# A change to a kernel

A Trainium2 kernel in Tile for eight cores. Each change is traced through the code before it is run; then its result is given, and at the end why.

## The inputs

From the reference program:

~~~python
kernel_name = 'mk_decoder_preln_d1_seqx_r4_aa447e'
~~~

The reference program's inputs, by name, type and shape, before any split over the cores:

~~~text
x: bfloat16 [2, 512, 512]
ctx_2048: bfloat16 [2, 1024, 512]
mask_BxSxS2_ff0: bfloat16 [2, 512, 1024]
L0_attn_wq: bfloat16 [512, 2048]
L0_attn_bq: bfloat16 [2048]
L0_attn_wkv: bfloat16 [512, 1024]
L0_attn_bkv: bfloat16 [1024]
L0_attn_wo: bfloat16 [2048, 512]
L0_xattn_wq: bfloat16 [512, 512]
L0_xattn_bq: bfloat16 [512]
L0_xattn_wk: bfloat16 [512, 512]
L0_xattn_bk: bfloat16 [512]
L0_xattn_wv: bfloat16 [512, 512]
L0_xattn_bv: bfloat16 [512]
L0_xattn_wo: bfloat16 [512, 512]
L0_xattn_bo: bfloat16 [512]
L0_ffn_w_gate: bfloat16 [2048, 512]
L0_ffn_w_up: bfloat16 [2048, 512]
L0_ffn_w_down: bfloat16 [512, 2048]
L0_ffn_ln_weight: bfloat16 [2048]
~~~

## The kernel

This version passes the check below.

~~~python
import numpy as np
import ml_dtypes
from concourse import mybir
import concourse.bass as bass
AF = mybir.ActivationFunctionType
AX = mybir.AxisListType
OP = mybir.AluOpType
BF = mybir.dt.bfloat16
F32 = mybir.dt.float32
F16 = mybir.dt.float16
U16 = mybir.dt.uint16
ALL8 = ("core_a", "core_b", "hbm")
GRP = ("core_a", "core_b")
MAGIC = 12582912.0
BIG = 1.0e30
HMAGIC = 1536.0
def input_shard_spec():
    return {
        "x": ("hbm", None, None),
        "ctx_2048": ("hbm", None, None),
        "mask_BxSxS2_ff0": (None, ALL8, None),
        "L0_attn_wq": (None, GRP),
        "L0_attn_bq": (GRP,),
        "L0_attn_wkv": (None, GRP),
        "L0_attn_bkv": (GRP,),
        "L0_xattn_wq": (ALL8, None),
        "L0_xattn_wk": (GRP, None),
        "L0_xattn_bk": (GRP,),
        "L0_xattn_wv": (GRP, None),
        "L0_xattn_bv": (GRP,),
        "L0_xattn_wo": (ALL8, None),
        "L0_ffn_w_gate": (ALL8, None),
        "L0_ffn_w_up": (ALL8, None),
        "L0_ffn_w_down": (None, ALL8),
    }
def _constants():
    d, t = 128, 512
    pos = np.arange(t, dtype=np.float32)[:, None]
    i = np.arange(0, d, 2, dtype=np.float32)
    ang = pos * np.exp(-(np.log(np.float32(10000.0)) * i / d))
    pe = np.zeros((t, d), np.float32)
    pe[:, 0::2] = np.sin(ang)
    pe[:, 1::2] = np.cos(ang)
    ident = np.eye(128, dtype=np.float32)
    q = np.arange(128)[:, None]
    k = np.arange(128)[None, :]
    causal = np.where(k <= q, 0.0, BIG)
    return np.concatenate([ident, causal, pe.T], axis=1).astype(ml_dtypes.bfloat16)
def kernel(tc, ins, outs):
    nc = tc.nc
    E = mybir.EngineType
    V, S, G, T = nc.vector, nc.scalar, nc.gpsimd, nc.tensor
    rg = [list(range(8))]
    cdram = nc.inline_tensor(_constants(), name="kconst")
    with tc.sbuf_pool(name="cst", bufs=1) as cp, tc.sbuf_pool(name="wrk", bufs=2) as wp, \
         tc.psum_pool(name="ps", bufs=1) as pp:
        def bank(tag, shape, dt=F32, bufs=None):
            return pp.tile(shape, dt, tag=tag, name=tag, bufs=bufs)
        def keep_clock(n, p=None):
            p = bank("O", [128, 512], F32, 1) if p is None else p
            for i in range(n):
                T.matmul(p[:], ones[:, 0:128], ones[:], start=True, stop=True)
        def mm_bank():
            return bank("S", [128, 512], F32, 3)
        SP, AQ = nc.sync, nc.scalar
        xt = cp.tile([128, 4, 512], BF, name="xt", tag="xt")
        xr = ins["x"][0].rearrange("(i p) e -> p i e", p=128)
        for i in range(4):
            (SP if i % 2 == 0 else AQ).dma_start(out=xt[:, i, :], in_=xr[:, i, :])
        cst = cp.tile([128, 768], BF, name="cst")
        SP.dma_start(out=cst[:, 0:128], in_=cdram[:, 0:128])
        ident = cst[:, 0:128]
        causal = cst[:, 128:256]
        peT = cst[:, 256:768]
        wkv = cp.tile([128, 4, 256], BF, name="wkv", tag="wkv")
        SP.dma_start(out=wkv[:], in_=ins["L0_attn_wkv"][:, :].rearrange("(c p) n -> p c n", p=128))
        wq = cp.tile([128, 4, 512], BF, name="wq", tag="wq")
        AQ.dma_start(out=wq[:], in_=ins["L0_attn_wq"][:, :].rearrange("(c p) n -> p c n", p=128))
        bqk_b = cp.tile([128, 8], BF, name="bqk_b")
        SP.dma_start(out=bqk_b[:, 0:4], in_=ins["L0_attn_bq"][:].rearrange("(h d) -> d h", d=128))
        SP.dma_start(out=bqk_b[:, 4:5], in_=ins["L0_attn_bkv"][0:128].rearrange("(d o) -> d o", o=1))
        SP.dma_start(out=bqk_b[:, 5:6], in_=ins["L0_attn_bkv"][128:256].rearrange("(d o) -> d o", o=1))
        SP.dma_start(out=cst[:, 128:768], in_=cdram[:, 128:768])
        bv_b = cp.tile([128, 128], BF, name="bv_b")
        G.memset(bv_b[:], 0.0)
        SP.dma_start(out=bv_b[0:1, :], in_=ins["L0_xattn_bv"][:].rearrange("(o d) -> o d", o=1))
        bk2_b = cp.tile([128, 2], BF, name="bk2_b")
        V.memset(bk2_b[:], 0.0)
        for rr in range(2):
            V.memset(bk2_b[64 * rr + 32:64 * rr + 33, :], 1.0)
            SP.dma_start(out=bk2_b[64 * rr:64 * rr + 32, :], in_=ins["L0_xattn_bk"][:].rearrange("(a r d) -> r d a", a=2, r=2)[rr])
        wkvx = cp.tile([128, 2, 512], BF, name="wkvx", tag="wkvx")
        SP.dma_start(out=wkvx[:, 0, :], in_=ins["L0_xattn_wk"][:, :])
        SP.dma_start(out=wkvx[:, 1, :], in_=ins["L0_xattn_wv"][:, :])
        ctx = cp.tile([128, 8, 512], BF, name="ctx", tag="ctx")
        SP.dma_start(out=ctx[:], in_=ins["ctx_2048"][0].rearrange("(i p) e -> p i e", p=128))
        wx = cp.tile([128, 512], BF, name="wx", tag="wx")
        SP.dma_start(out=wx[0:64, :], in_=ins["L0_xattn_wq"][:, :])
        SP.dma_start(out=wx[64:128, :], in_=ins["L0_xattn_wo"][:, :])
        xbq = cp.tile([128, 512], BF, name="xbq")
        G.memset(xbq[:], 0.0)
        SP.dma_start(out=xbq[0:1, :], in_=ins["L0_xattn_bq"][:].rearrange("(o d) -> o d", o=1))
        wff = cp.tile([128, 3, 1024], BF, name="wff")
        SP.dma_start(out=wff[:, 0, :].rearrange("p (a h) -> p a h", a=2), in_=ins["L0_ffn_w_gate"][:, :].rearrange("(a p) h -> p a h", p=128))
        SP.dma_start(out=wff[:, 1, :].rearrange("p (a h) -> p a h", a=2), in_=ins["L0_ffn_w_up"][:, :].rearrange("(a p) h -> p a h", p=128))
        SP.dma_start(out=wff[:, 2, :].rearrange("p (a h) -> p a h", a=4), in_=ins["L0_ffn_w_down"][:, :].rearrange("(a p) h -> p a h", p=128))
        x3g = cp.tile([128, 8, 512], BF, name="x3g", tag="x3")
        x3 = x3g[0:64]
        xg = x3g[64:128]
        SP.dma_start(out=x3, in_=ins["x"][0].rearrange("(s p) e -> p s e", p=64))
        maskq = cp.tile([128, 1024], BF, name="maskq")
        SP.dma_start(out=maskq[:], in_=ins["mask_BxSxS2_ff0"][:, :, :].rearrange("b q k -> (b q) k"))
        onef = cp.tile([128, 4], F32, name="onef")
        V.memset(onef[:], 1.0)
        ones = cp.tile([128, 512], BF, name="ones")
        V.memset(ones[:], 1.0)
        v_aug = cp.tile([128, 4, 128], BF, name="v_aug")
        ident16 = cp.tile([128, 128], F16, name="ident16")
        nhalf = cp.tile([128, 4], F32, name="nhalf")
        V.memset(nhalf[:], -0.5)
        phalf = cp.tile([128, 1], F32, name="phalf")
        V.memset(phalf[:], 0.5)
        warm = cp.tile([128, 4], F32, name="warm")
        G.tensor_tensor(out=warm[:, 0:1], in0=onef[:, 0:1], in1=nhalf[:, 0:1], op=OP.pow)
        ISQ = float(np.float32(1.0 / np.sqrt(32)))
        def later_constants():
            t = {}
            for name, shape, dt, val in (("wkT", [128, 4, 4, 64], BF, 0.0), ("vx", [128, 8, 4, 33], BF, 1.0), ("ab", [128, 4], F32, 0.0),
                                         ("onesf", [128, 128], F32, 1.0), ("mneg2", [128, 8, 128], BF, 0.0), ("magic", [128, 1], F32, HMAGIC), ("nmagic", [128, 1], F32, -HMAGIC), ("m192", [128, 1], F32, 192.0),
                                         *((f"qx{rr}{pr}", [128, 4, 128], BF, 0.0) for rr in range(2) for pr in range(2))):
                t[name] = cp.tile(shape, dt, name=name, tag=name)
                G.memset(t[name][:], val)
            qx = [[t[f"qx{rr}{pr}"] for pr in range(2)] for rr in range(2)]
            return [t[n] for n in ("wkT", "vx", "ab", "onesf", "mneg2", "magic", "nmagic", "m192")] + [qx]
        bqk = cp.tile([128, 8], F32, name="bqk")
        ISQ = float(np.float32(1.0 / np.sqrt(32)))
        bk2 = cp.tile([128, 2], F32, name="bk2")
        kg = cp.tile([128, 8, 2, 1024], BF, name="kg", tag="kg")
        unit = cp.tile([128, 1], F32, name="unit")
        V.memset(unit[:], 0.0)
        for rr in range(2):
            V.memset(unit[64 * rr + 32:64 * rr + 33, :].bitcast(BF), 1.0)
        kgf = kg[:].rearrange("p r a f -> p (r a f)").bitcast(F32)
        vg = cp.tile([128, 8, 8 * 132], BF, name="vg", tag="vg")
        xwg = cp.tile([128, 8, 8, 64], BF, name="xwg")
        sg = cp.tile([128, 8, 4], F32, name="sg")
        wfg = cp.tile([128, 8, 2, 1024], BF, name="wfg")
        og = [cp.tile([128, 2, 8, 64] if n == 0 else [128, 8, 64], BF, name=f"og{n}") for n in range(3)]
        shared = [xg, kg[:], vg[:], xwg[:], sg[:], *(o[:] for o in og)]
        with tc.collective(replica_groups=rg, shared_outs=shared, sems=len(shared)) as cc:
            sems = list(cc.sems)
            def ordered(fn, *a, **k):
                with tc.manual_schedule(engines={E.Pool}):
                    return fn(*a, **k)
            def gather(dst, src, pat="R p f -> S p R f"):
                s = sems.pop(0)
                pairs = list(zip(dst, src)) if isinstance(dst, list) else [(dst, src)]
                inc = sum(ordered(cc.remote_dma_broadcast_einops, d, f, remote_sem=s, repeat=pat) for d, f in pairs)
                cc.wait_inc(s, inc, acquire=[d for d, _ in pairs])
            def scatter(dst, src, pat):
                s = sems.pop(0)
                inc = ordered(cc.remote_dma_broadcast_einops, dst, src, remote_sem=s, rearrange=pat)
                cc.wait_inc(s, inc, acquire=[dst])
            early = tc.manual_schedule(engines={E.PE, E.DVE, E.Activation})
            early.__enter__()
            mv = cp.tile([128, 4, 2], F32, name="mv")
            sts, ves, rss = [], [], []
            def ln_stats(i):
                sts.append(wp.tile([128, 6], F32, tag="bn", name="bn"))
                V.bn_stats(out=sts[i][:], in_=xt[:, i, :])
            def ln_rstd(i):
                V.bn_aggr(out=mv[:, i, :], in_=sts[i][:])
                ves.append(wp.tile([128, 1], F32, tag="ve", name="ve", bufs=4))
                V.tensor_scalar(out=ves[i][:], in0=mv[:, i, 1:2], scalar1=1e-5, scalar2=None, op0=OP.add)
                rss.append(wp.tile([128, 1], F32, tag="rs", name="rs", bufs=4))
                G.tensor_tensor(out=rss[i][:], in0=ves[i][:], in1=nhalf[:, 0:1], op=OP.pow)
            xn = cp.tile([128, 4, 512], BF, name="xn", tag="xn")
            for i in range(4):
                ln_stats(i)
                if i:
                    ln_rstd(i - 1)
            ln_rstd(3)
            for i in range(4):
                V.tensor_scalar(out=xn[:, i, :], in0=xt[:, i, :], scalar1=mv[:, i, 0:1], scalar2=rss[i][:], op0=OP.subtract, op1=OP.mult)
            wkT, vx, ab, onesf, mneg2, magic, nmagic, m192, qx = later_constants()
            for rr in range(2):
                rows = slice(64 * rr + 32, 64 * rr + 64)
                G.tensor_copy(out=kgf[rows], in_=unit[rows].broadcast_to([32, 8192]))
            keep_clock(14)
            xnT = cp.tile([128, 4, 512], BF, name="xnT", tag="xnT")
            pa = [mm_bank()[:].bitcast(BF) for a in range(2)]
            for i in range(4):
                for c in range(4):
                    T.transpose(pa[c // 2][:, (c % 2) * 512 + i * 128:(c % 2) * 512 + (i + 1) * 128], xn[:, i, c * 128:(c + 1) * 128], ident)
            for c in range(4):
                (S.copy if c // 2 else V.tensor_copy)(out=xnT[:, c, :], in_=pa[c // 2][:, (c % 2) * 512:(c % 2 + 1) * 512])
            V.tensor_scalar(out=bqk[:, 0:4], in0=bqk_b[:, 0:4], scalar1=-float(np.float32(1.0 / np.sqrt(128.0))), scalar2=None, op0=OP.mult)
            V.tensor_copy(out=bqk[:, 4:6], in_=bqk_b[:, 4:6])
            V.tensor_copy(out=ident16[:], in_=ident)
            kT = cp.tile([128, 512], BF, name="kT")
            qT = cp.tile([128, 4, 512], BF, name="qT", tag="qT")
            SC = float(np.float32(1.0 / np.sqrt(128.0)))
            def proj(dst, w, bias, on_act, is_q):
                p = mm_bank()
                for c in range(4):
                    T.matmul(p[:], w(c), xnT[:, c, :], start=c == 0, stop=c == 3 and not is_q)
                if is_q:
                    T.matmul(p[:], ident, peT, start=False, stop=True)
                def evacuate():
                    if on_act:
                        S.activation(out=dst, in_=p[:], func=AF.Identity, bias=bias, scale=-SC)
                    elif is_q:
                        V.tensor_scalar(out=dst, in0=p[:], scalar1=-SC, scalar2=bias, op0=OP.mult, op1=OP.add)
                    else:
                        V.scalar_tensor_tensor(out=dst, in0=p[:], scalar=bias, in1=peT, op0=OP.add, op1=OP.add)
                return evacuate
            proj(kT[:], lambda c: wkv[:, c, 0:128], bqk[:, 4:5], False, False)()
            def q_head(h):
                return proj(qT[:, h, :], lambda c: wq[:, c, h * 128:(h + 1) * 128], bqk[:, h:h + 1], h != 1, True)
            q_head(0)()
            q_head(1)()
            qs = cp.tile([128, 4], F32, name="qs")
            wxq = cp.tile([128, 512], BF, name="wxq", tag="wxq")
            wxT = cp.tile([128, 512], BF, name="wxT")
            wvT = cp.tile([128, 4, 128], BF, name="wvT")
            ctxT = cp.tile([128, 4, 1024], BF, name="ctxT", tag="ctxT")
            kx = cp.tile([128, 2, 1024], BF, name="kx", tag="kx")
            wxt = {}
            def tr8(blocks, dst, eng):
                p = mm_bank()[:].bitcast(BF)
                for n, b in enumerate(blocks):
                    T.transpose(p[:, n * 128:(n + 1) * 128], b, ident)
                eng(out=dst, in_=p[:, 0:128 * len(blocks)])
            def v_self():
                p = mm_bank()
                for i in range(4):
                    for c in range(4):
                        T.matmul(p[:, i * 128:(i + 1) * 128], xnT[:, c, i * 128:(i + 1) * 128], wkv[:, c, 128:256], start=c == 0, stop=c == 3)
                S.copy(out=v_aug[:].rearrange("p i d -> p (i d)"), in_=p[:])
            def wx_scale():
                V.tensor_reduce(out=qs[:, 0:1], in_=wx[:], axis=AX.X, op=OP.max, apply_absolute_value=True)
                V.tensor_scalar(out=qs[:, 1:2], in0=qs[:, 0:1], scalar1=1.0 / 127.0, scalar2=1e-8, op0=OP.mult, op1=OP.max)
                V.reciprocal(out=qs[:, 2:3], in_=qs[:, 1:2])
            def wx_quant():
                wt = wp.tile([128, 512], F32, name="wt", tag="qt", bufs=2)
                V.tensor_scalar(out=wt[:], in0=wx[:], scalar1=qs[:, 2:3], scalar2=MAGIC, op0=OP.mult, op1=OP.add)
                V.tensor_scalar(out=wxq[:], in0=wt[:], scalar1=MAGIC, scalar2=qs[:, 1:2], op0=OP.subtract, op1=OP.mult)
            def wx_trans():
                tr8([wxq[:, c * 128:(c + 1) * 128] for c in range(4)], wxT[:], S.copy)
                gather(xwg[:], wxT[:].rearrange("p (a o) -> p a o", a=8), "R p a o -> S p a R o")
            def w_trans():
                p = mm_bank()[:].bitcast(BF)
                for n in range(8):
                    T.transpose(p[:, n * 128:(n + 1) * 128], wkvx[:, n // 4, (n % 4) * 128:(n % 4 + 1) * 128], ident)
                S.copy(out=wkT[:, :, :, 0:32], in_=p[:, 0:512].rearrange("p (c h d) -> p c h d", c=4, h=4))
                S.copy(out=wvT[:].rearrange("p c o -> p (c o)"), in_=p[:, 512:1024])
            def ctx_trans(c):
                tr8([ctx[:, i, c * 128:(c + 1) * 128] for i in range(8)], ctxT[:, c, :], S.copy if c % 2 else V.tensor_copy)
            def abs_sum(n):
                V.tensor_reduce(out=ab[:, n:n + 1], in_=wff[:, n, :], axis=AX.X, op=OP.add, apply_absolute_value=True)
            def k_proj(pr, half):
                p = mm_bank()
                for c in range(4):
                    T.matmul(p[:], wkT[:, c, 2 * pr:2 * pr + 2, :].rearrange("p h d -> p (h d)"), ctxT[:, c, half * 512:(half + 1) * 512], start=c == 0, stop=c == 3)
                def evacuate():
                    S.activation(out=kx[:, pr, half * 512:(half + 1) * 512], in_=p[:], func=AF.Identity, bias=bk2[:, pr:pr + 1])
                return evacuate
            scatter(xg, x3, "R p S f -> S p R f")
            xres = cp.tile([128, 512], BF, name="xres")
            nc.sync.dma_start(out=xres[0:64, :], in_=xg[:, 0, :])
            nc.sync.dma_start(out=xres[64:128, :], in_=xg[:, 1, :])
            wor = ins["L0_attn_wo"][:, :].rearrange("(g p) n -> p g n", p=128)
            wo = []
            def load_wo(i):
                wo.append(cp.tile([128, 4, 512], BF, name=f"wo{i}", tag=("xt", "xn", "wq", "xnT")[i]))
                nc.sync.dma_start(out=wo[i][:], in_=wor[:, 4 * i:4 * i + 4, :])
            load_wo(0)
            load_wo(1)
            oT = [cp.tile([128, 8, 2, 64] if n == 0 else [128, 8, 64], BF, name=f"oT{n}") for n in range(3)]
            def v_proj(half):
                p = mm_bank()
                T.matmul(p[:].rearrange("p (i d) -> p i d", i=4), ones[:, 0:128], bv_b[:].unsqueeze(1).broadcast_to([128, 4, 128]), start=True, stop=False, skip_group_check=True)
                for i in range(4):
                    for c in range(4):
                        T.matmul(p[:, i * 128:(i + 1) * 128], ctxT[:, c, (half * 4 + i) * 128:(half * 4 + i + 1) * 128], wvT[:, c, :], start=False, stop=c == 3, skip_group_check=True)
                return lambda: S.copy(out=vx[:, half * 4:half * 4 + 4, :, 0:32], in_=p[:].rearrange("p (i h d) -> p i h d", i=4, h=4))
            units = [((0, qb), (1, qb)) for qb in (3, 2, 1, 0)] + [((2, 0), (2, 3)), ((2, 1), (2, 2)), ((3, 2), (3, 3)), ((3, 0), (3, 1))]
            NU = len(units)
            sa = {}
            def sa_cols(u):
                n = [(qb + 1) * 128 for h, qb in units[u]]
                return n, (0, n[0])
            def sa_scores(u):
                if u >= NU:
                    return
                sp = bank("ST", [128, 2, 512], F32, 2)
                for rr, (h, qb) in enumerate(units[u]):
                    n = (qb + 1) * 128
                    T.matmul(sp[:, rr, 0:n], qT[:, h, qb * 128:(qb + 1) * 128], kT[:, 0:n], start=True, stop=False, skip_group_check=True)
                    T.matmul(sp[:, rr, n - 128:n], ident, causal, start=False, stop=True, skip_group_check=True)
                sa["s", u] = sp
            def sa_max(u):
                if u >= NU:
                    return
                n, _ = sa_cols(u)
                sp = sa["s", u]
                m = wp.tile([128, 2], F32, tag="mt", name="mx", bufs=4)
                if n[0] == n[1]:
                    V.tensor_reduce(out=m[:], in_=sp[:, :, 0:n[0]], axis=AX.X, op=OP.min)
                else:
                    for rr in range(2):
                        V.tensor_reduce(out=m[:, rr:rr + 1], in_=sp[:, rr, 0:n[rr]], axis=AX.X, op=OP.min)
                sa["s", u] = sp, m
            def sa_exp(u):
                if not 0 <= u < NU:
                    return
                n, at = sa_cols(u)
                sp, nb = sa.pop(("s", u))
                l = wp.tile([128, 2], F32, tag="ls", name="ls", bufs=3)
                P = wp.tile([128, 1024], BF, tag="P", name="P")
                for rr in range(2):
                    S.activation(out=P[:, at[rr]:at[rr] + n[rr]], in_=sp[:, rr, 0:n[rr]], func=AF.Exp, scale=-1.0, bias=nb[:, rr:rr + 1], accum_out=l[:, rr:rr + 1])
                sa[u] = P, l
            def sa_norm(u):
                if not 0 <= u < NU:
                    return
                n, at = sa_cols(u)
                P, l = sa[u]
                rl = wp.tile([128, 2], F32, tag="rl", name="rl")
                V.reciprocal(out=rl[:], in_=l[:])
                for rr in range(2):
                    cols = slice(at[rr], at[rr] + n[rr])
                    V.tensor_scalar(out=P[:, cols], in0=P[:, cols], scalar1=rl[:, rr:rr + 1], scalar2=None, op0=OP.mult)
            def sa_trans(u):
                if not 0 <= u < NU:
                    return
                n = sum(sa_cols(u)[0])
                P, l = sa.pop(u)
                p = mm_bank()[:].bitcast(BF)
                for k in range(n // 128):
                    T.transpose(p[:, k * 128:(k + 1) * 128], P[:, k * 128:(k + 1) * 128], ident)
                pT = sa["p", u] = wp.tile([128, 1024], BF, tag="pT", name="pT", bufs=4)
                (S.copy if u in (0,) else V.tensor_copy)(out=pT[:, 0:n], in_=p[:, 0:n])
            def sa_pv(u):
                if not 0 <= u < NU:
                    return
                n, at = sa_cols(u)
                pT = sa.pop(("p", u))
                op = bank("O", [128, 512], F32, 1)
                (h, qb), (h1, qb1) = units[u]
                if h != h1:
                    for k in range(qb + 1):
                        T.matmul(op[:, 0:256].rearrange("p (r q) -> p r q", r=2), v_aug[:, k, :],
                                 pT[:, 0:2 * n[0]].rearrange("p (r f) -> p r f", r=2)[:, :, k * 128:(k + 1) * 128], start=k == 0, stop=k == qb)
                    dst = oT[0][:, qb * 2:qb * 2 + 2].rearrange("p s h t -> p h s t")
                else:
                    for k in range(max(qb, qb1) + 1):
                        for rr, (_, q) in enumerate(units[u]):
                            if k <= q:
                                T.matmul(op[:, rr * 128:(rr + 1) * 128], v_aug[:, k, :], pT[:, at[rr] + k * 128:at[rr] + (k + 1) * 128],
                                         start=k + rr == 0, stop=k == q, skip_group_check=True)
                    dst = oT[h - 1][:].rearrange("p (g s) t -> p g s t", s=2)[:, qb:qb1 + 1:qb1 - qb]
                S.activation(out=dst, in_=op[:, 0:256].rearrange("p (h s t) -> p h s t", h=2, s=2), func=AF.Identity, bias=bqk[:, 5:6])
                if u == 3:
                    scatter(og[0][:], oT[0][:], "R p S h t -> S p h R t")
                if u == 5:
                    scatter(og[1][:], oT[1][:], "R p S t -> S p R t")
            def sa_pv_last():
                op = mm_bank()
                first = True
                for u in (7, 6):
                    n, at = sa_cols(u)
                    pT = sa.pop(("p", u))
                    for rr, (_, qb) in enumerate(units[u]):
                        for k in range(qb + 1):
                            T.matmul(op[:, qb * 128:(qb + 1) * 128], v_aug[:, k, :], pT[:, at[rr] + k * 128:at[rr] + (k + 1) * 128],
                                     start=first, stop=k == qb, skip_group_check=True)
                            first = False
                S.activation(out=oT[2][:].rearrange("p s t -> p (s t)"), in_=op[:], func=AF.Identity, bias=bqk[:, 5:6])
                scatter(og[2][:], oT[2][:], "R p S t -> S p R t")
            pws = []
            def o_proj(heads, gs=range(4)):
                if not pws:
                    pws.append(bank("ST", [128, 2, 512], F32, 2))
                    T.matmul(pws[0][:, 0, :], ident, xres[:], start=True, stop=False)
                pw = pws[0]
                for g in gs:
                    for h in heads:
                        src = og[0][:, h, 2 * g:2 * g + 2, :] if h < 2 else og[h - 1][:, 2 * g:2 * g + 2, :]
                        T.matmul(pw[:, 0, :], src.rearrange("p r t -> p (r t)"), wo[g][:, h, :], start=False, stop=g + h == 6)
            V.tensor_copy(out=bk2[:], in_=bk2_b[:])
            sa_scores(0)
            sa_max(0)
            sa_scores(1)
            sa_exp(0)
            v_self()
            sa_max(1)
            q2_evacuate = q_head(2)
            between = {0: [(q2_evacuate,), (lambda: q_head(3)(),), (abs_sum, 0)],
                       1: [(w_trans,), (ctx_trans, 0), (ctx_trans, 1), (wx_scale,)],
                       2: [(ctx_trans, 2), (ctx_trans, 3), (wx_quant,)],
                       3: [(lambda: k_proj(0, 0)(),), (wx_trans,)],
                       4: [(lambda: k_proj(0, 1)(),)],
                       5: [(lambda: k_proj(1, 0)(),)]}
            for u in range(6):
                sa_scores(u + 2)
                if u == 0:
                    sa_norm(0)
                sa_exp(u + 1)
                sa_max(u + 2)
                if u == 5:
                    sa_exp(7)
                todo = between.get(u, [])
                for f, *a in todo[:1]:
                    f(*a)
                sa_trans(u)
                sa_norm(u + 1)
                for f, *a in todo[1:]:
                    f(*a)
                if u == 1:
                    maskx = cp.tile([128, 1024], BF, name="maskx", tag="wkvx")
                    for b in range(2):
                        nc.sync.dma_start(out=maskx[64 - 64 * b:128 - 64 * b, :], in_=ins["mask_BxSxS2_ff0"][b])
                if u == 0:
                    load_wo(2)
                    load_wo(3)
                sa_pv(u - 1)
            k11 = k_proj(1, 1)
            sa_norm(7)
            sa_trans(6)
            o_proj((0,), range(1))
            sa_trans(7)
            k11()
            sa_pv(5)
            abs_sum(2)
            abs_sum(1)
            o_proj((1,), range(1))
            sa_pv_last()
            gather(sg[:], ab[:])
            o_proj((0, 1), range(1, 4))
            gather([kg[64 * rr:64 * rr + 32] for rr in range(2)], [kx[64 * rr:64 * rr + 32] for rr in range(2)], "R p a f -> S p R a f")
            early.__exit__(None, None, None)
            wfT = cp.tile([128, 2, 1024], BF, name="wfT", tag="qT")
            bo_b = cp.tile([128, 512], BF, name="bo_b")
            nc.sync.dma_start(out=bo_b[:], in_=ins["L0_xattn_bo"][:].partition_broadcast(128))
            lnw = cp.tile([128, 2048], BF, name="lnw", tag="kx")
            nc.sync.dma_start(out=lnw[:], in_=ins["L0_ffn_ln_weight"][:].partition_broadcast(128))
            order = tc.manual_schedule(engines={E.PE, E.DVE, E.Activation})
            order.__enter__()
            def tern_trans(n, p=None):
                if n < 2:
                    src = [wff[:, n, a * 512 + c * 128:a * 512 + (c + 1) * 128] for c in range(4) for a in range(2)]
                else:
                    src = [wff[:, n, a * 256 + c * 128:a * 256 + (c + 1) * 128] for c in range(2) for a in range(4)]
                p = (mm_bank()[:] if p is None else p).bitcast(BF)
                for k, blk in enumerate(src):
                    T.transpose(p[:, k * 128:(k + 1) * 128], blk, ident)
                return p
            o_proj((2,))
            sm = cp.tile([128, 4], F32, name="sm")
            V.tensor_reduce(out=sm[:], in_=sg[:].rearrange("p r f -> p f r"), axis=AX.X, op=OP.add)
            p = mm_bank()
            T.matmul(p[:, 0:4], onesf[:], sm[:], start=True, stop=True)
            o_proj((3,))
            tern0 = tern_trans(0)
            mean = cp.tile([128, 4], F32, name="mean")
            V.tensor_scalar(out=mean[:], in0=p[:, 0:4], scalar1=1.0 / (2048.0 * 512.0), scalar2=1e-5, op0=OP.mult, op1=OP.max)
            inv = cp.tile([128, 4], F32, name="inv")
            V.reciprocal(out=inv[:], in_=mean[:])
            def ternary(n, dst, p=None):
                p = tern_trans(1) if n == 1 else p
                t = wff[:, 2, :] if n == 2 else wp.tile([128, 2, 512], BF, tag="pT", name="tern", bufs=4)[:].rearrange("p a f -> p (a f)")
                S.activation(out=t, in_=p, func=AF.Identity, scale=inv[:, n:n + 1], bias=m192[:])
                def finish(step=None):
                    if step != 1:
                        V.tensor_scalar(out=t, in0=t, scalar1=191.0, scalar2=193.0, op0=OP.max, op1=OP.min)
                    if step != 0:
                        V.tensor_scalar(out=dst, in0=t, scalar1=192.0, scalar2=None, op0=OP.subtract)
                return finish
            tern0 = ternary(0, wfT[:, 0, :], tern0)
            pw = pws[0]
            wfT2 = cp.tile([128, 1024], BF, name="wfT2", tag="wq")
            v_proj(0)()
            v_proj(1)()
            gather(vg[:], vx[:].rearrange("p k h d -> p (k h d)"))
            tern1 = ternary(1, wfT[:, 1, :])
        xx = cp.tile([128, 2, 512], F32, name="xx", tag="xn")
        x1 = xx[:, 0, :]
        x1b = xx[:, 1, :]
        KEEP = {"xqT": 0, "oqT": 5, "x3T": 16}
        def norm_quant(src, floor, tag, dequant, after=lambda xm: None, st=None):
            if st is None:
                st = wp.tile([128, 6], F32, tag="bn", name="bn")[:]
                V.bn_stats(out=st, in_=src)
            m2 = wp.tile([128, 2], F32, tag="mv2", name="mv2")
            V.bn_aggr(out=m2[:], in_=st)
            s = wp.tile([128, 6], F32, tag="qsc", name="qsc", bufs=4)
            V.tensor_scalar(out=s[:, 3:4], in0=m2[:, 1:2], scalar1=1e-5, scalar2=floor * floor, op0=OP.add, op1=OP.mult)
            G.tensor_tensor(out=s[:, 4:5], in0=s[:, 3:4], in1=phalf[:], op=OP.pow)
            G.tensor_tensor(out=s[:, 5:6], in0=s[:, 3:4], in1=nhalf[:, 0:1], op=OP.pow)
            xm = wp.tile([128, 512], F32, tag="qt", name="xm", bufs=2)
            V.tensor_scalar(out=xm[:], in0=src, scalar1=m2[:, 0:1], scalar2=None, op0=OP.subtract)
            after(xm)
            a = amax_of(xm[:])
            V.tensor_scalar(out=s[:, 1:2], in0=a[:], scalar1=s[:, 4:5], scalar2=1.0 / 127.0, op0=OP.max, op1=OP.mult)
            V.reciprocal(out=s[:, 2:3], in_=s[:, 1:2])
            V.tensor_scalar(out=s[:, 0:1], in0=s[:, 1:2], scalar1=s[:, 5:6], scalar2=floor, op0=OP.mult, op1=OP.mult)
            t = wp.tile([128, 512], F16, tag="fq", name="qh", bufs=4)
            V.tensor_scalar(out=t[:], in0=xm[:], scalar1=s[:, 2:3], scalar2=HMAGIC, op0=OP.mult, op1=OP.add)
            if not dequant:
                return s, transposed16(t, tag)
            q = wp.tile([128, 512], BF, tag="qq", name="qq", bufs=1)
            V.tensor_scalar(out=q[:], in0=t[:], scalar1=HMAGIC, scalar2=s[:, 0:1], op0=OP.subtract, op1=OP.mult)
            tern0(0)
            return s, transposed(q, tag)
        def amax_of(src):
            a = wp.tile([128, 1], F32, tag="amax", name="amax")
            V.tensor_reduce(out=a[:], in_=src, axis=AX.X, op=OP.max, apply_absolute_value=True)
            return a
        def transposed(q, tag):
            keep_clock(KEEP[tag])
            d = wp.tile([128, 4, 128], BF, tag="actT", name=tag)
            tr8([q[:, c * 128:(c + 1) * 128] for c in range(4)], d[:].rearrange("p c t -> p (c t)"), V.tensor_copy)
            return d
        def tr16(t, dst, on_act):
            p = mm_bank()[:].bitcast(F16)
            for n in range(4):
                T.transpose(p[:, n * 128:(n + 1) * 128], t[:, n * 128:(n + 1) * 128], ident16[:])
            if on_act:
                S.activation(out=dst, in_=p[:, 0:512], func=AF.Identity, bias=nmagic[:])
            else:
                V.tensor_scalar(out=dst, in0=p[:, 0:512], scalar1=HMAGIC, scalar2=None, op0=OP.subtract)
        def transposed16(t, tag):
            keep_clock(KEEP[tag])
            d = wp.tile([128, 4, 128], BF, tag="actT", name=tag)
            ps = [mm_bank()[:].bitcast(F16) for h in range(2)]
            for n in range(4):
                T.transpose(ps[n // 2][:, (n % 2) * 128:(n % 2 + 1) * 128], t[:, n * 128:(n + 1) * 128], ident16[:])
            V.tensor_scalar(out=d[:, 0:2, :], in0=ps[0][:, 0:256].rearrange("p (c t) -> p c t", c=2), scalar1=HMAGIC, scalar2=None, op0=OP.subtract)
            S.activation(out=d[:, 2:4, :], in_=ps[1][:, 0:256].rearrange("p (c t) -> p c t", c=2), func=AF.Identity, bias=nmagic[:])
            return d
        sc, xqT = norm_quant(pw[:, 0, :], 127.0e-8, "xqT", True, lambda xm: S.copy(out=x1, in_=pw[:, 0, :]))
        tern2p = tern_trans(2, bank("ST", [128, 2, 512], F32, 2)[:, 0, :])
        tern0(1)
        tern1()
        G.tensor_tensor(out=x1b, in0=x1, in1=bo_b[:], op=OP.add)
        def q_proj(a):
            ps = [mm_bank() for pr in range(2)]
            for kk in range(2):
                for c in range(5):
                    for pr in range(2):
                        jp = 4 * a + 2 * kk + pr
                        o = ps[pr][64 * pr:64 * pr + 64, kk * 128:(kk + 1) * 128]
                        if c < 4:
                            T.matmul(o, xwg[:, 2 * c, jp, :], xqT[:, c, :], start=c == 0, stop=False)
                        else:
                            T.matmul(o, xbq[:, 64 * jp:64 * jp + 64], ones[:, 0:128], start=False, stop=True)
            for rr in range(2):
                for pr in range(2):
                    dst = qx[rr][pr][64 * rr:64 * rr + 32, 2 * a:2 * a + 2, :]
                    src = ps[pr][64 * pr + 32 * rr:64 * pr + 32 * rr + 32, 0:256].rearrange("p (j q) -> p j q", j=2)
                    if pr and not a:
                        V.tensor_scalar(out=dst, in0=src, scalar1=ISQ, scalar2=None, op0=OP.mult)
                    else:
                        S.activation(out=dst, in_=src, func=AF.Copy, scale=ISQ)
        q_proj(0)
        keep_clock(1)
        tern2 = ternary(2, wfT2[:], tern2p)
        vgv = vg[:].rearrange("p r (k h d) -> p r k h d", k=8, h=4)
        ocx = cp.tile([128, 4, 512], F32, name="ocx", tag="x3")
        oraw = ocx[:, 2:4, :].rearrange("p a f -> p (a f)")[:, 0:528].rearrange("p (j h d) -> p j h d", j=4, h=4)
        oc = ocx[:, 0, :].rearrange("p (j h d) -> p j h d", j=4, h=4)
        oam = cp.tile([128, 4], F32, name="oam")
        XU = [(j, pr) for j in range(4) for pr in range(2)]
        fills = [(u, hf) for u in range(8) for hf in range(2)]
        mts = {}
        pts = {}
        ring = [0]
        def x_bank():
            ring[0] += 1
            return bank("O", [128, 512], F32, 1) if ring[0] % 4 == 0 else mm_bank()
        def x_fill(i):
            if i >= len(fills):
                return
            u, hf = fills[i]
            j, pr = XU[u]
            if i == 0:
                sps = [mm_bank()[:], bank("O", [128, 512], F32, 1)[:]]
            else:
                st = bank("ST", [128, 2, 512], F32, 2)
                sps = [st[:, rr, :] for rr in range(2)]
            for rr in range(2):
                for b in range(2):
                    T.matmul(sps[rr][64 * b:64 * b + 64, :], qx[rr][pr][64 * rr:64 * rr + 64, j, 64 * b:64 * b + 64],
                             kg[64 * rr:64 * rr + 64, j * 2 + b, pr, hf * 512:(hf + 1) * 512], start=True, stop=True)
            for rr in range(2):
                jk = wp.tile([128, 512], BF, tag="jk", name="jk")
                if hf == 0:
                    mt = mts[u, rr] = wp.tile([128, 1], F32, tag="mt", name="mt", bufs=4)
                    dst, prev = mt[:], 3.0e38
                else:
                    dst, prev = mneg2[:, u, 64 * rr + 32:64 * rr + 33], mts[u, rr][:]
                V.tensor_tensor_reduce(out=jk[:], in0=sps[rr], in1=maskq[:, hf * 512:(hf + 1) * 512], scale=-1.0, scalar=prev,
                                       op0=OP.add, op1=OP.min, accum_out=dst)
        def x_scores_T(u, hf, sts=None):
            j, pr = XU[u]
            if sts is None:
                sts = [x_bank()[:] for rr in range(2)]
            for b in range(2):
                for k in range(4):
                    keys = slice((hf * 4 + k) * 128, (hf * 4 + k + 1) * 128)
                    for rr in range(2):
                        rows = slice(64 * rr, 64 * rr + 64)
                        T.matmul(sts[rr][:, k * 128 + b * 64:k * 128 + (b + 1) * 64], (maskq if rr == b else maskx)[rows, keys],
                                 ident[rows, rows], start=b + k == 0, stop=False, skip_group_check=True)
                    for rr in range(2):
                        rows = slice(64 * rr, 64 * rr + 64)
                        T.matmul(sts[rr][:, k * 128 + b * 64:k * 128 + (b + 1) * 64], kg[rows, j * 2 + b, pr, keys],
                                 qx[rr][pr][rows, j, 64 * b:64 * b + 64], start=False, stop=b + k == 4, skip_group_check=True)
            return sts
        def x_exp(u, hf, sts=None, mid=None):
            if sts is None:
                sts = x_scores_T(u, hf)
            pT = pts[u, hf] = wp.tile([128, 2, 512], BF, tag="pT", name="pT", bufs=4)
            for rr in range(2):
                S.activation(out=pT[:, rr, :], in_=sts[rr], func=AF.Exp)
                if mid and not rr:
                    mid()
        def x_pvmt(u, m, warm=0):
            op = x_bank()
            if u >= 0:
                j, pr = XU[u]
                ov = op[:, 0:132].rearrange("p (h b d) -> p h b d", h=2, b=2)
                for hf in range(2):
                    if warm:
                        keep_clock(2 if hf == 0 else 2, bank("ST", [128, 2, 512], F32, 2)[:, 0, :])
                    pT = pts.pop((u, hf))
                    for rr in range(2):
                        r = pr * 2 + rr
                        for k in range(4):
                            T.matmul(ov[:, rr], pT[:, rr, k * 128:(k + 1) * 128],
                                     vgv[:, j * 2:j * 2 + 2, hf * 4 + k, r, :], start=hf + rr + k == 0, stop=hf * 4 + k == 7, skip_group_check=True)
                halves = [ov[64 * b:64 * b + 64, :, b, :] for b in range(2)]
            if m < 8:
                jm, pm = XU[m]
                T.matmul(op[:, 256:384], mneg2[:, m, :], ident, start=u < 0, stop=True, skip_group_check=True)
                for rr in range(2):
                    S.copy(out=qx[rr][pm][64 * rr + 32:64 * rr + 64, jm, :], in_=op[64 * rr + 32:64 * rr + 64, 256:384])
            if u >= 5:
                if u == 5:
                    x_norm(2, 0, oraw[:, 2, 0:2])
                rls = [wp.tile([128, 4], F32, tag="rl", name="rl") for b in range(2)]
                for b in range(2):
                    V.reciprocal(out=rls[b][64 * b:64 * b + 64, 0:2], in_=halves[b][:, :, 32])
                for b in range(2):
                    rows = slice(64 * b, 64 * b + 64)
                    V.tensor_tensor(out=oc[rows, j, 2 * pr:2 * pr + 2], in0=halves[b][:, :, 0:32], in1=rls[b][rows, 0:2].unsqueeze(2).broadcast_to([64, 2, 32]), op=OP.mult)
            elif u >= 0:
                for b in range(2):
                    S.copy(out=oraw[64 * b:64 * b + 64, j, 2 * pr:2 * pr + 2], in_=halves[b])
                if pr:
                    pend.append(j)
        pend = []
        def x_norm_pending():
            while pend:
                jn = pend.pop()
                x_norm(jn, 0, oraw[:, jn])
        def x_norm(j, h, src):
            n = src.shape[1]
            rl = wp.tile([128, 4], F32, tag="rl", name="rl")
            V.reciprocal(out=rl[:, 0:n], in_=src[:, :, 32])
            V.tensor_tensor(out=oc[:, j, h:h + n], in0=src[:, :, 0:32], in1=rl[:, 0:n].unsqueeze(2).broadcast_to([128, n, 32]), op=OP.mult)
        x_fill(0)
        x_fill(1)
        q_proj(1)
        wfd = [cp.tile([128, 8, 512], BF, name=f"wfd{n}", tag=t) for n, t in enumerate(("ctx", "ctxT"))]
        with tc.collective(replica_groups=rg, shared_outs=[wfg[:]], sems=1) as cc:
            inc = ordered(cc.remote_dma_broadcast_einops, wfg[:], wfT[:], remote_sem=cc.sems[0], repeat="R p n f -> S p R n f")
            cc.wait_inc(cc.sems[0], inc, acquire=[wfg[:]])
        x_fill(2)
        keep_clock(2)
        x_pvmt(-1, 0)
        x_fill(3)
        x_exp(0, 0)
        x_fill(4)
        for u in range(6):
            if u == 0:
                x_exp(0, 1, mid=lambda: x_pvmt(-1, 1))
            else:
                x_pvmt(u - 1, u + 1)
            x_fill(2 * u + 5)
            x_norm_pending()
            if u:
                x_exp(u, 1)
            if u >= 9:
                x_fill(2 * u + 6)
            x_exp(u + 1, 0)
            if u < 9:
                x_fill(2 * u + 6)
        x_norm_pending()
        spare = [bank("ST", [128, 2, 512], F32, 2) for n in range(2)]
        s61 = x_scores_T(6, 1, [spare[0][:, rr, :] for rr in range(2)])
        x_pvmt(-1, 7)
        x_exp(6, 1, s61)
        x_pvmt(5, 8)
        x_exp(7, 0, x_scores_T(7, 0, [spare[1][:, rr, :] for rr in range(2)]))
        x_exp(7, 1)
        tern2()
        with tc.collective(replica_groups=rg, shared_outs=[wfd[0][:], wfd[1][:]], sems=1) as cc:
            inc = sum(ordered(cc.remote_dma_broadcast_einops, wfd[n][:], wfT2[:, n * 512:(n + 1) * 512], remote_sem=cc.sems[0], repeat="R p f -> S p R f") for n in range(2))
            cc.wait_inc(cc.sems[0], inc, acquire=[wfd[0][:], wfd[1][:]])
        x_pvmt(6, 8)
        V.tensor_reduce(out=oam[:, 0:1], in_=ocx[:, 0, 0:448], axis=AX.X, op=OP.max, apply_absolute_value=True)
        V.tensor_scalar(out=oam[:, 0:1], in0=oam[:, 0:1], scalar1=127.0e-8, scalar2=None, op0=OP.max)
        x_pvmt(7, 8, 2)
        ocf = ocx[:, 0, :]
        V.tensor_reduce(out=oam[:, 1:2], in_=ocx[:, 0, 448:512], axis=AX.X, op=OP.max, apply_absolute_value=True)
        V.tensor_scalar(out=oam[:, 2:3], in0=oam[:, 1:2], scalar1=oam[:, 0:1], scalar2=1.0 / 127.0, op0=OP.max, op1=OP.mult)
        V.reciprocal(out=oam[:, 3:4], in_=oam[:, 2:3])
        ot = wp.tile([128, 512], F16, tag="fq", name="ot", bufs=4)
        V.tensor_scalar(out=ot[:], in0=ocf, scalar1=oam[:, 3:4], scalar2=HMAGIC, op0=OP.mult, op1=OP.add)
        oqT = transposed16(ot, "oqT")
        x2 = ocx[:, 1, :]
        st2 = wp.tile([128, 2, 6], F32, tag="bn2", name="st2", bufs=1)
        phs = [mm_bank() for h in range(2)]
        for h in range(2):
            for c in range(4):
                T.matmul(phs[h][:, 0:256], oqT[:, c, :], xwg[:, 2 * c + 1, 4 * h:4 * h + 4, :].rearrange("p r o -> p (r o)"), start=c == 0, stop=c == 3)
        for h in range(2):
            cols = slice(256 * h, 256 * h + 256)
            V.scalar_tensor_tensor(out=x2[:, cols], in0=phs[h][:, 0:256], scalar=oam[:, 2:3], in1=x1b[:, cols], op0=OP.mult, op1=OP.add)
        for h in range(2):
            V.bn_stats(out=st2[:, h, :], in_=x2[:, 256 * h:256 * h + 256])
        sc, x3T = norm_quant(x2, 1.0e-5, "x3T", False, st=st2[:])
        fs = cp.tile([128, 16], F32, name="fs")
        V.tensor_tensor(out=fs[:, 0:2], in0=mean[:, 0:2], in1=sc[:, 0:1].broadcast_to([128, 2]), op=OP.mult)
        wvt = cp.tile([128, 2, 2048], F32, name="wvt", tag="kg")
        w = wvt[:, 0, :]
        vv = wvt[:, 1, :]
        st4 = cp.tile([128, 16], F32, name="st4")
        ths, pgs = {}, {}
        FC = [(0, 2), (2, 2), (4, 2), (6, 1), (7, 1)]
        def f_mm(c):
            r0, nr = FC[c]
            n = nr * 256
            if c in (2, 3):
                pg = pgs[c] = [mm_bank()[:], (mm_bank() if c == 2 else bank("O", [128, 512], F32, 1))[:]]
            else:
                st = bank("ST", [128, 2, 512], F32, 2)
                pg = pgs[c] = [st[:, u, :] for u in range(2)]
            for u in range(2):
                wv = wfg[:, :, u, :].rearrange("p r (h i) -> p r h i", h=4)
                for hc in range(4):
                    T.matmul(pg[u][:, 0:n], x3T[:, hc, :], wv[:, r0:r0 + nr, hc, :], start=hc == 0, stop=hc == 3)
            if c < 4:
                f_th(c)
        def f_th(c):
            n = FC[c][1] * 256
            th = ths[c] = wp.tile([128, 512], F32, tag="qt", name="th", bufs=2)
            S.activation(out=th[:, 0:n], in_=pgs[c][0][:, 0:n], func=AF.Silu, scale=fs[:, 0:1])
        def f_glu(c):
            r0, nr = FC[c]
            n = nr * 256
            sl = slice(r0 * 256, (r0 + nr) * 256)
            th, pg = ths[c], pgs[c]
            V.tensor_tensor(out=w[:, sl], in0=th[:, 0:n], in1=pg[1][:, 0:n], op=OP.mult)
            if c == 4:
                V.tensor_reduce(out=fs[:, 5:6], in_=st4[:, 0:4], axis=AX.X, op=OP.add)
            (V if c == 4 else G).tensor_tensor(out=vv[:, sl], in0=w[:, sl], in1=lnw[:, sl], op=OP.mult)
        def f_sq(c):
            r0, nr = FC[c]
            sq = wp.tile([128, 512], BF, tag="jk", name="sq")
            S.activation(out=sq[:, 0:nr * 256], in_=w[:, r0 * 256:(r0 + nr) * 256], func=AF.Square, accum_out=st4[:, c:c + 1])
        def f_max(c):
            r0, nr = FC[c]
            V.tensor_reduce(out=st4[:, 8 + c:9 + c], in_=vv[:, r0 * 256:(r0 + nr) * 256], axis=AX.X, op=OP.max, apply_absolute_value=True)
        f_mm(0)
        V.reciprocal(out=fs[:, 9:10], in_=fs[:, 1:2])
        V.tensor_scalar(out=fs[:, 9:10], in0=fs[:, 9:10], scalar1=1e-8, scalar2=None, op0=OP.mult)
        V.tensor_scalar(out=fs[:, 4:5], in0=fs[:, 9:10], scalar1=fs[:, 9:10], scalar2=1e-36, op0=OP.mult, op1=OP.max)
        V.tensor_scalar(out=fs[:, 14:15], in0=mean[:, 2:3], scalar1=1e-5, scalar2=None, op0=OP.mult)
        f_mm(1)
        f_mm(2)
        for c in range(5):
            f_glu(c)
            f_sq(c)
            if c < 2:
                f_mm(c + 3)
            if c == 2:
                f_th(4)
            if 0 < c < 4:
                f_max(c - 1)
        keep_clock(14)
        KS = 1e-10 / 2048.0
        V.tensor_scalar(out=fs[:, 15:16], in0=fs[:, 5:6], scalar1=KS, scalar2=fs[:, 4:5], op0=OP.mult, op1=OP.add)
        f_max(3)
        V.tensor_scalar(out=fs[:, 6:7], in0=st4[:, 4:5], scalar1=KS, scalar2=fs[:, 15:16], op0=OP.mult, op1=OP.add)
        G.tensor_tensor(out=fs[:, 7:8], in0=fs[:, 6:7], in1=nhalf[:, 0:1], op=OP.pow)
        f_max(4)
        V.tensor_reduce(out=fs[:, 8:9], in_=st4[:, 8:13], axis=AX.X, op=OP.max)
        V.reciprocal(out=fs[:, 10:11], in_=fs[:, 8:9])
        V.tensor_scalar(out=fs[:, 12:13], in0=fs[:, 10:11], scalar1=fs[:, 7:8], scalar2=127.0, op0=OP.min, op1=OP.mult)
        hT = cp.tile([128, 16, 128], BF, name="hT", tag="xt")
        qs4 = []
        def f_quant(c):
            t = wp.tile([128, 512], F16, tag="fq", name="fq", bufs=4)
            if c % 2:
                S.activation(out=t[:], in_=vv[:, c * 512:(c + 1) * 512], func=AF.Identity, scale=fs[:, 12:13], bias=magic[:])
            else:
                V.tensor_scalar(out=t[:], in0=vv[:, c * 512:(c + 1) * 512], scalar1=fs[:, 12:13], scalar2=HMAGIC, op0=OP.mult, op1=OP.add)
            return t
        def f_trans(c, t):
            tr16(t, hT[:, c * 4:c * 4 + 4, :].rearrange("p a t -> p (a t)"), c == 1)
        def f_down(c, half):
            for k in range(4):
                ci = c * 4 + k
                T.matmul(pds[half][:, 0, 0:256], hT[:, ci, :], wfd[ci % 2][:, ci // 2, half * 256:(half + 1) * 256], start=ci == 0, stop=ci == 15)
        pds = [bank("ST", [128, 2, 512], F32, 2) for half in range(2)]
        ts = [f_quant(c) for c in range(4)]
        f_trans(0, ts[0])
        f_trans(1, ts[1])
        f_trans(2, ts[2])
        f_down(0, 0)
        f_trans(3, ts[3])
        V.reciprocal(out=fs[:, 11:12], in_=fs[:, 12:13])
        V.tensor_scalar(out=fs[:, 13:14], in0=fs[:, 11:12], scalar1=fs[:, 7:8], scalar2=fs[:, 14:15], op0=OP.mult, op1=OP.mult)
        for c in range(1, 4):
            f_down(c, 0)
        for c in range(4):
            f_down(c, 1)
        order.__exit__(None, None, None)
        res = [cp.tile([128, 512], BF, name=f"res{h}", tag=t) for h, t in enumerate(("wx", "wxq"))]
        finb = cp.tile([128, 2, 8, 256], BF, name="fin", tag="vg")
        with tc.collective(replica_groups=rg, shared_outs=[finb[:, 0], finb[:, 1]], sems=2) as cc:
            for h in range(2):
                V.scalar_tensor_tensor(out=res[h][:, 0:256], in0=pds[h][:, 0, 0:256], scalar=fs[:, 13:14], in1=x2[:, h * 256:(h + 1) * 256], op0=OP.mult, op1=OP.add)
                inc = cc.remote_dma_broadcast_einops(finb[:, h], res[h][:, 0:256], remote_sem=cc.sems[h], repeat="R p f -> S p R f")
                cc.wait_inc(cc.sems[h], inc, acquire=[finb[:, h]])
                for b in range(2):
                    (nc.sync if b else nc.scalar).dma_start(out=outs[0][b].rearrange("(r t) e -> t r e", r=8)[:, :, h * 256:(h + 1) * 256], in_=finb[64 * b:64 * b + 64, h])
~~~

## The check

Each version is built for the chip and then run in the instruction-level simulator with its race detector on. The run must end, and the outputs must be finite and agree with the reference within bounds. A version can fail by a data race, a semaphore race, a deadlock, NaN or inf, wrong values, a read of memory that it has not written, or a refusal by the build. The simulator fills memory that was never written with NaN and refuses most reads of bytes that still belong to an earlier tile. Tile gives a tile its slot at its first write; tiles of one tag take their slots in the order in which the code first writes them, while other ready work may be reordered; a deadlock over slots is found when the kernel is built.

## Change 1, to the kernel above

~~~diff
--- before.py
+++ after.py
@@ -505,10 +505,10 @@
             V.tensor_scalar(out=s[:, 1:2], in0=a[:], scalar1=s[:, 4:5], scalar2=1.0 / 127.0, op0=OP.max, op1=OP.mult)
             V.reciprocal(out=s[:, 2:3], in_=s[:, 1:2])
             V.tensor_scalar(out=s[:, 0:1], in0=s[:, 1:2], scalar1=s[:, 5:6], scalar2=floor, op0=OP.mult, op1=OP.mult)
+            if not dequant:
+                return s, transposed16(quant16(xm[:], s[:, 2:3]), tag)
             t = wp.tile([128, 512], F16, tag="fq", name="qh", bufs=4)
             V.tensor_scalar(out=t[:], in0=xm[:], scalar1=s[:, 2:3], scalar2=HMAGIC, op0=OP.mult, op1=OP.add)
-            if not dequant:
-                return s, transposed16(t, tag)
             q = wp.tile([128, 512], BF, tag="qq", name="qq", bufs=1)
             V.tensor_scalar(out=q[:], in0=t[:], scalar1=HMAGIC, scalar2=s[:, 0:1], op0=OP.subtract, op1=OP.mult)
             tern0(0)
@@ -530,12 +530,17 @@
                 S.activation(out=dst, in_=p[:, 0:512], func=AF.Identity, bias=nmagic[:])
             else:
                 V.tensor_scalar(out=dst, in0=p[:, 0:512], scalar1=HMAGIC, scalar2=None, op0=OP.subtract)
+        def quant16(src, scale):
+            ts = [wp.tile([128, 256], F16, tag="fqh", name="fqh", bufs=2) for h in range(2)]
+            for h in range(2):
+                V.tensor_scalar(out=ts[h][:], in0=src[:, 256 * h:256 * h + 256], scalar1=scale, scalar2=HMAGIC, op0=OP.mult, op1=OP.add)
+            return ts
         def transposed16(t, tag):
             keep_clock(KEEP[tag])
             d = wp.tile([128, 4, 128], BF, tag="actT", name=tag)
             ps = [mm_bank()[:].bitcast(F16) for h in range(2)]
             for n in range(4):
-                T.transpose(ps[n // 2][:, (n % 2) * 128:(n % 2 + 1) * 128], t[:, n * 128:(n + 1) * 128], ident16[:])
+                T.transpose(ps[n // 2][:, (n % 2) * 128:(n % 2 + 1) * 128], t[n // 2][:, (n % 2) * 128:(n % 2 + 1) * 128], ident16[:])
             V.tensor_scalar(out=d[:, 0:2, :], in0=ps[0][:, 0:256].rearrange("p (c t) -> p c t", c=2), scalar1=HMAGIC, scalar2=None, op0=OP.subtract)
             S.activation(out=d[:, 2:4, :], in_=ps[1][:, 0:256].rearrange("p (c t) -> p c t", c=2), func=AF.Identity, bias=nmagic[:])
             return d
@@ -667,9 +672,7 @@
                 x_norm(jn, 0, oraw[:, jn])
         def x_norm(j, h, src):
             n = src.shape[1]
-            rl = wp.tile([128, 4], F32, tag="rl", name="rl")
-            V.reciprocal(out=rl[:, 0:n], in_=src[:, :, 32])
-            V.tensor_tensor(out=oc[:, j, h:h + n], in0=src[:, :, 0:32], in1=rl[:, 0:n].unsqueeze(2).broadcast_to([128, n, 32]), op=OP.mult)
+            G.tensor_tensor(out=oc[:, j, h:h + n], in0=src[:, :, 0:32], in1=src[:, :, 32:33].broadcast_to([128, n, 32]), op=OP.divide)
         x_fill(0)
         x_fill(1)
         q_proj(1)
@@ -700,9 +703,9 @@
         x_norm_pending()
         spare = [bank("ST", [128, 2, 512], F32, 2) for n in range(2)]
         s61 = x_scores_T(6, 1, [spare[0][:, rr, :] for rr in range(2)])
+        x_pvmt(5, 8)
         x_pvmt(-1, 7)
         x_exp(6, 1, s61)
-        x_pvmt(5, 8)
         x_exp(7, 0, x_scores_T(7, 0, [spare[1][:, rr, :] for rr in range(2)]))
         x_exp(7, 1)
         tern2()
@@ -717,9 +720,7 @@
         V.tensor_reduce(out=oam[:, 1:2], in_=ocx[:, 0, 448:512], axis=AX.X, op=OP.max, apply_absolute_value=True)
         V.tensor_scalar(out=oam[:, 2:3], in0=oam[:, 1:2], scalar1=oam[:, 0:1], scalar2=1.0 / 127.0, op0=OP.max, op1=OP.mult)
         V.reciprocal(out=oam[:, 3:4], in_=oam[:, 2:3])
-        ot = wp.tile([128, 512], F16, tag="fq", name="ot", bufs=4)
-        V.tensor_scalar(out=ot[:], in0=ocf, scalar1=oam[:, 3:4], scalar2=HMAGIC, op0=OP.mult, op1=OP.add)
-        oqT = transposed16(ot, "oqT")
+        oqT = transposed16(quant16(ocf, oam[:, 3:4]), "oqT")
         x2 = ocx[:, 1, :]
         st2 = wp.tile([128, 2, 6], F32, tag="bn2", name="st2", bufs=1)
         phs = [mm_bank() for h in range(2)]
~~~

### Trace

1. The diff, hunk by hunk.
 - `norm_quant`: the `not dequant` return now goes through `quant16` and comes before the "fq" tile `t`.
 - New `quant16`: two `[128, 256]` F16 tiles, tag "fqh", `bufs=2`. `transposed16` takes a list and indexes `t[n // 2]`.
 - `x_norm`: a Vector reciprocal and multiply with an "rl" tile become one `G.tensor_tensor` with `OP.divide`.
 - `x_pvmt(5, 8)` moves ahead of `x_pvmt(-1, 7)` and `x_exp(6, 1, s61)`.
 - `oqT` is built from `quant16(ocf, oam[:, 3:4])`.

2. Names and indices. `quant16` is a closure defined before the first `norm_quant` call, and its `ts` is local, so the later `ts = [f_quant(c) ...]` is separate. For n = 0..3 the indices are (0, 0:128), (0, 128:256), (1, 0:128), (1, 128:256). Tile 0 holds source columns 0:256 and tile 1 holds 256:512, so the four blocks are the same ones as `t[:, n*128:(n+1)*128]`. The callers of `transposed16` are the two changed ones, and both pass lists. `tr16` still gets whole tiles from `f_quant`. The dequant path still builds its own `t`, which feeds `q`.

3. Slots of "fqh". The first call (oqT) writes tiles 0 and 1, and PE transposes read them. The second call (x3T) writes tiles 2 and 3, which must wait for those transposes. The x3T values depend on x2, hence on matmuls from oqT, hence on those transposes. Nothing older waits on the new tiles, so no slot cycle forms. "fq" loses two users, leaving one `qh` and four `f_quant` tiles on 4 slots; `qh` is read by the subtract that produces `q`, long before.

4. Space: do two more 512-byte slots fit? Large cp tags in bytes, in code order: xt 4096, cst 1536, wkv 2048, wq 4096, bv_b 256, wkvx 2048, ctx 8192, wx 1024, xbq 1024, wff 6144, x3 8192, maskq 2048, ones 1024, v_aug 1024, ident16 256, which is 43008. Then wkT 2048, vx 2112, onesf 512, mneg2 2048, four qx 4096, kg 32768, vg 16896, xwg 8192, sg 128, wfg 32768: 144576. Then og 4096, xn 4096, xnT 4096, kT 1024, qT 4096, wxq, wxT and wvT 3072, ctxT 8192, kx 4096, xres 1024, oT 4096, bo_b 1024: 183488. The 21 small tiles, padded to 32 bytes, add 736: 184224.
 wp: qt 4096, P 4096, pT 8192, fq 4096, qq 1024, actT 2048, jk 2048 give 25600. Small tags (bn 64, ve 128, rs 128, mt 128, ls 96, rl 64, mv2 64, qsc 128, amax 64, bn2 64) give 928.
 The old total is 210752; the new one is 211776. The Trainium skill's SBUF page gives about 208 KiB usable on trn2, about 212,800 bytes. It fits with about 1,000 to spare. That is tight, and an unseen reservation would be the only thing against it.

5. `x_norm` on GpSimd: are the operands legal? GpSimd cannot touch PSUM, as the Trainium skill's PSUM page states. `src` is `oraw[:, jn]` or `oraw[:, 2, 0:2]`, a view of `ocx`, which comes from `cp`, so SBUF. The destination `oc` is `ocx[:, 0]`, also SBUF. Shapes for n = 4: `[128, 4, 32]`, divisor `[128, 4, 1]` broadcast to `[128, 4, 32]`; for n = 2 they are `[128, 2, 32]`. All are fp32 from partition 0. `OP.pow` already runs on this engine through the same instruction; whether `divide` does, the Trainium skill does not say. No printed line shows a refusal. The value is numerator over the sum column 32, equal to the old product up to rounding. The divisor is a sum of exponentials, as it was for the reciprocal.

6. Order around the new Pool instruction. `oraw[:, j]` is written by `S.copy` in `x_pvmt(u)` for u = 0..4. `pend` gets j = 0 at u = 1 and j = 1 at u = 3, and `x_norm_pending` follows in the code. For j = 2, halves 0:2 come from `x_pvmt(4, 6)`, before `x_pvmt(5, 8)` calls `x_norm(2, 0, ...)`. So each read is traced after its write, and Tile derives the cross-engine wait from the tile accesses. The writes at j = 2 are disjoint: Pool covers heads 0:2, Vector heads 2:4. The reduction over `ocx[:, 0, 0:448]` is on Vector and reads Pool's output, a dependency on the same tile that gets a semaphore.

7. Does one Pool divide read what another Pool instruction wrote on a different core's partitions? The Pool warning about consecutive instructions would matter then. The divides read ScalarE output and write disjoint columns, so no such read exists.

8. Could Pool block? Its queue also issues the remote broadcasts. The wfd broadcast waits for `wfT2`, produced by `tern2()` on Vector. Even if that were placed ahead of `x_norm(2)`, `tern2` does not read `oc`. The first Vector reader of Pool's output is the 0:448 reduction, issued after `tern2()` and after the broadcast's producer. The wait goes one way only.

9. The moved `x_pvmt(5, 8)`. It pops `(5, 0)` and `(5, 1)`, written in loop trips u = 4 and u = 5. With m = 8 it skips the `mneg2` part and touches no `qx`. `x_pvmt(-1, 7)` still precedes `x_scores_T(7, 0)`, which needs `qx` for unit 7; `mneg2[:, 7]` came from fill 15, at u = 5. Unit 6 scores use the values installed by `x_pvmt(4, 6)`.

10. Banks and pT slots with the new order. Both calls take one `x_bank`, so the ring count after the pair is unchanged. Before them, the last ring banks were x_exp(6, 0)'s two score banks, freed by exponentials earlier on Activation. `s61` holds spare[0] of "ST" until x_exp(6, 1); neither call uses "ST", since `warm` is 0. `x_pvmt(5)` frees its bank by Vector reciprocals and multiplies on "rl" (2 slots, 2 tiles), none needing later PE work. pT: live are (5,0), (5,1), (6,0); unit 5's pair is now released earlier, then (6,1), (7,0), (7,1) are written. With 4 slots this is looser than before.

11. Weighing. No fault found. The riskiest new access is the Pool divide over `oraw`, closed by `oraw` being a view of the SBUF tile `ocx` and by the traced order of the `S.copy` writes. Second is the margin of about 1,000 bytes. Remaining doubt concerns `divide` on Pool and any unseen SBUF reservation; the forecast is a pass.

Verdict before the run: it passes the check (chance of passing: 83 in 100).

### Result

The version was refused by the build.

~~~text
AssertionError: tensor_tensor on nc.gpsimd: divide with in0 dt.float32, in1 dt.float32 and out dt.float32 has no Pool-engine datapath: with a floating-point out the Pool engine runs only pow, or add, subtract and mult on floating-point inputs (neuron-cc: NCC_IBIR766 "the Pool engine only supports pow/add/subtract/mult for float TensorTensor", or NCC_IXCG966 / NCC_IXCG083 when in0 is a 32- or 64-bit integer); use nc.vector.tensor_tensor
~~~

## Trying a fix

The build refuses a `tensor_tensor` on `nc.gpsimd`: `divide` with fp32 `in0`, `in1` and `out` has no Pool datapath. With a floating-point output Pool runs only pow, add, subtract and mult. Change 1 put the one such call into `x_norm`, where `oraw` is divided by its sum column 32. Step 5 left the operation open, and the legality of operands says nothing of it. A repair has to supply the quotient from permitted operations. `V.reciprocal` into an "rl" tile restores the removed divisor, and `G.tensor_tensor` with `OP.mult` keeps the wide work on Pool. Moving the whole division to Vector would give that move up; a Pool pow would need a new constant of -1. The other Pool `tensor_tensor` calls use pow, add or mult, so no second place needs mending.

~~~diff
--- before.py
+++ after.py
@@ -673,5 +673,7 @@
         def x_norm(j, h, src):
             n = src.shape[1]
-            G.tensor_tensor(out=oc[:, j, h:h + n], in0=src[:, :, 0:32], in1=src[:, :, 32:33].broadcast_to([128, n, 32]), op=OP.divide)
+            rl = wp.tile([128, 4], F32, tag="rl", name="rl")
+            V.reciprocal(out=rl[:, 0:n], in_=src[:, :, 32])
+            G.tensor_tensor(out=oc[:, j, h:h + n], in0=src[:, :, 0:32], in1=rl[:, 0:n].unsqueeze(2).broadcast_to([128, n, 32]), op=OP.mult)
         x_fill(0)
         x_fill(1)
~~~

An fp32 multiply is on the permitted list, and its operands are SBUF views. The "rl" tag existed already, so no space is added. The new risk is that Vector's later "rl" writes wait for Pool's multiply, which needs only the reciprocal and `oraw`; the wfd broadcast comes after `tern2()` and closes no cycle. The refusal may have hidden an allocation failure, since only about 1,000 bytes are counted as spare, but the count looks complete. Chance of passing: 86 in 100.

The patched version passed the check.

The run confirms that a Vector reciprocal and a Pool multiply in `x_norm` build and pass the check; the patched version was not run on a chip. The patch cures the fault for the check, since no Pool divide is left. It gives up part of the move: the reciprocal is again on Vector, with its "rl" tile and a handover to Pool. The other hunks passed only together with it, and the sum of about 1,000 spare bytes stays unconfirmed.

## Why change 1 failed

The rule comes from the builder's assertion: that an engine runs `tensor_tensor` with one opcode does not mean that it runs it with another, and for floating-point outputs the Pool engine has a short list of opcodes. Before the change the division was a `V.reciprocal` followed by a Vector multiply, so the Pool list never applied to these lines. Which of the calls of `x_norm` met the assertion is not printed; likely it was the first that `x_norm_pending` makes.

On a chip. The build refuses this version, so no program exists and nothing reaches a chip.

The trace in hindsight. Step 5 went wrong. It reached the deciding place, left the opcode open and went on with "No printed line shows a refusal." That treated missing evidence as permission: memory, shape, dtype and value had been checked, the opcode had not. The printed kernel gave a warning: its Pool `tensor_tensor` calls use only `OP.pow`, `OP.add` and `OP.mult`, while the passing `x_norm` normalises by a Vector reciprocal and a multiply. Step 11 named the divide as the riskiest access, yet closed it on `oraw` being in SBUF and on the order of the `S.copy` writes, which say nothing of the opcode; it kept `divide` only as a remaining doubt and still forecast a pass.

Step 4's conclusion that the tiles fit holds, since the patched version keeps the two new slots and passes, though its exact byte sum is not confirmed. The order argued in steps 9 and 10 was never exercised by the refused version; the patched version keeps it and passes.

To carry over. When elementwise float work moves to the Pool engine, check the opcode itself as well as memory, shape and dtype: per the message a float-output `tensor_tensor` there is limited to pow, or add, subtract and mult on floating-point inputs, so a divide can become a reciprocal (on Vector, or a pow of -1) and a mult, or both of these can stay on Vector, as before the change.
